# Reordered TensorEngine accumulation with deferred low-part matmuls, a moved half-transpose, and resequenced prologue gathers and scratch writes

A Trainium2 kernel in raw Bass, reviewed for correctness before it was run.

## The reference

~~~python
import numpy as np
import jax
import jax.numpy as jnp
def _softmax(x, axis=-1):
    return jax.nn.softmax(x, axis=axis)
def _gelu(x):
    return jax.nn.gelu(x, approximate=True)
def _silu(x):
    return jax.nn.silu(x)
def _sigmoid(x):
    return jax.nn.sigmoid(x)
def _layernorm(x, axis=-1, eps=1e-05):
    m = jnp.mean(x, axis=axis, keepdims=True)
    v = jnp.var(x, axis=axis, keepdims=True)
    return (x - m) / jnp.sqrt(v + eps)
def _scatter_add(tgt, idx, src, axis=0):
    return tgt.at[idx].add(src)
def _segment_sum(src, seg, n):
    return jax.ops.segment_sum(src, seg, n)
kernel_name = 'mk_dlrm_tower_d1_rec_r8_1bdcd7'
def setup_inputs(seed: int=0):
    np.random.seed(seed)
    _w = jnp.asarray
    def _rec_inputs():
        import jax
        import jax.numpy as jnp
        _tk = jax.random.key(seed)
        dense_ctx = jax.random.normal(jax.random.fold_in(_tk, 190), (1024, 16), jnp.float32)
        ids = jnp.stack([jax.random.randint(jax.random.fold_in(_tk, 200 + f), (1024,), 0, v, jnp.int32) for f, v in enumerate([1250, 1250, 12500, 1000, 12500, 1000, 1000, 1250, 1000, 12500, 1250, 1250, 1000, 12500, 1000, 1000, 12500, 1250, 1000, 1250, 12500, 125000, 1000, 12500, 12500, 1250, 12500, 1250, 12500, 125000, 125000, 12500, 125000, 125000, 1250, 12500, 125000, 125000, 12500])], axis=1)
        tbl_0 = 0.05 * jax.random.normal(jax.random.fold_in(_tk, 500 + 0), (1250, 16), jnp.float32)
        tbl_1 = 0.05 * jax.random.normal(jax.random.fold_in(_tk, 500 + 1), (1250, 16), jnp.float32)
        tbl_2 = 0.05 * jax.random.normal(jax.random.fold_in(_tk, 500 + 2), (12500, 16), jnp.float32)
        tbl_3 = 0.05 * jax.random.normal(jax.random.fold_in(_tk, 500 + 3), (1000, 16), jnp.float32)
        tbl_4 = 0.05 * jax.random.normal(jax.random.fold_in(_tk, 500 + 4), (12500, 16), jnp.float32)
        tbl_5 = 0.05 * jax.random.normal(jax.random.fold_in(_tk, 500 + 5), (1000, 16), jnp.float32)
        tbl_6 = 0.05 * jax.random.normal(jax.random.fold_in(_tk, 500 + 6), (1000, 16), jnp.float32)
        tbl_7 = 0.05 * jax.random.normal(jax.random.fold_in(_tk, 500 + 7), (1250, 16), jnp.float32)
        tbl_8 = 0.05 * jax.random.normal(jax.random.fold_in(_tk, 500 + 8), (1000, 16), jnp.float32)
        tbl_9 = 0.05 * jax.random.normal(jax.random.fold_in(_tk, 500 + 9), (12500, 16), jnp.float32)
        tbl_10 = 0.05 * jax.random.normal(jax.random.fold_in(_tk, 500 + 10), (1250, 16), jnp.float32)
        tbl_11 = 0.05 * jax.random.normal(jax.random.fold_in(_tk, 500 + 11), (1250, 16), jnp.float32)
        tbl_12 = 0.05 * jax.random.normal(jax.random.fold_in(_tk, 500 + 12), (1000, 16), jnp.float32)
        tbl_13 = 0.05 * jax.random.normal(jax.random.fold_in(_tk, 500 + 13), (12500, 16), jnp.float32)
        tbl_14 = 0.05 * jax.random.normal(jax.random.fold_in(_tk, 500 + 14), (1000, 16), jnp.float32)
        tbl_15 = 0.05 * jax.random.normal(jax.random.fold_in(_tk, 500 + 15), (1000, 16), jnp.float32)
        tbl_16 = 0.05 * jax.random.normal(jax.random.fold_in(_tk, 500 + 16), (12500, 16), jnp.float32)
        tbl_17 = 0.05 * jax.random.normal(jax.random.fold_in(_tk, 500 + 17), (1250, 16), jnp.float32)
        tbl_18 = 0.05 * jax.random.normal(jax.random.fold_in(_tk, 500 + 18), (1000, 16), jnp.float32)
        tbl_19 = 0.05 * jax.random.normal(jax.random.fold_in(_tk, 500 + 19), (1250, 16), jnp.float32)
        tbl_20 = 0.05 * jax.random.normal(jax.random.fold_in(_tk, 500 + 20), (12500, 16), jnp.float32)
        tbl_21 = 0.05 * jax.random.normal(jax.random.fold_in(_tk, 500 + 21), (125000, 16), jnp.float32)
        tbl_22 = 0.05 * jax.random.normal(jax.random.fold_in(_tk, 500 + 22), (1000, 16), jnp.float32)
        tbl_23 = 0.05 * jax.random.normal(jax.random.fold_in(_tk, 500 + 23), (12500, 16), jnp.float32)
        tbl_24 = 0.05 * jax.random.normal(jax.random.fold_in(_tk, 500 + 24), (12500, 16), jnp.float32)
        tbl_25 = 0.05 * jax.random.normal(jax.random.fold_in(_tk, 500 + 25), (1250, 16), jnp.float32)
        tbl_26 = 0.05 * jax.random.normal(jax.random.fold_in(_tk, 500 + 26), (12500, 16), jnp.float32)
        tbl_27 = 0.05 * jax.random.normal(jax.random.fold_in(_tk, 500 + 27), (1250, 16), jnp.float32)
        tbl_28 = 0.05 * jax.random.normal(jax.random.fold_in(_tk, 500 + 28), (12500, 16), jnp.float32)
        tbl_29 = 0.05 * jax.random.normal(jax.random.fold_in(_tk, 500 + 29), (125000, 16), jnp.float32)
        tbl_30 = 0.05 * jax.random.normal(jax.random.fold_in(_tk, 500 + 30), (125000, 16), jnp.float32)
        tbl_31 = 0.05 * jax.random.normal(jax.random.fold_in(_tk, 500 + 31), (12500, 16), jnp.float32)
        tbl_32 = 0.05 * jax.random.normal(jax.random.fold_in(_tk, 500 + 32), (125000, 16), jnp.float32)
        tbl_33 = 0.05 * jax.random.normal(jax.random.fold_in(_tk, 500 + 33), (125000, 16), jnp.float32)
        tbl_34 = 0.05 * jax.random.normal(jax.random.fold_in(_tk, 500 + 34), (1250, 16), jnp.float32)
        tbl_35 = 0.05 * jax.random.normal(jax.random.fold_in(_tk, 500 + 35), (12500, 16), jnp.float32)
        tbl_36 = 0.05 * jax.random.normal(jax.random.fold_in(_tk, 500 + 36), (125000, 16), jnp.float32)
        tbl_37 = 0.05 * jax.random.normal(jax.random.fold_in(_tk, 500 + 37), (125000, 16), jnp.float32)
        tbl_38 = 0.05 * jax.random.normal(jax.random.fold_in(_tk, 500 + 38), (12500, 16), jnp.float32)
        _rk = jax.random.fold_in(_tk, 7)
        W_top1 = 0.0606339 * jax.random.normal(jax.random.fold_in(_tk, 801), (272, 512), jnp.float32)
        W_top2 = 0.0441942 * jax.random.normal(jax.random.fold_in(_tk, 802), (512, 256), jnp.float32)
        W_top3 = 0.0625 * jax.random.normal(jax.random.fold_in(_tk, 803), (256, 1), jnp.float32)
        b_top1 = jnp.zeros((512,), jnp.float32)
        b_top2 = jnp.zeros((256,), jnp.float32)
        return (dense_ctx, ids, tbl_0, tbl_1, tbl_2, tbl_3, tbl_4, tbl_5, tbl_6, tbl_7, tbl_8, tbl_9, tbl_10, tbl_11, tbl_12, tbl_13, tbl_14, tbl_15, tbl_16, tbl_17, tbl_18, tbl_19, tbl_20, tbl_21, tbl_22, tbl_23, tbl_24, tbl_25, tbl_26, tbl_27, tbl_28, tbl_29, tbl_30, tbl_31, tbl_32, tbl_33, tbl_34, tbl_35, tbl_36, tbl_37, tbl_38, W_top1, b_top1, W_top2, b_top2, W_top3)
    dense_ctx, ids, tbl_0, tbl_1, tbl_2, tbl_3, tbl_4, tbl_5, tbl_6, tbl_7, tbl_8, tbl_9, tbl_10, tbl_11, tbl_12, tbl_13, tbl_14, tbl_15, tbl_16, tbl_17, tbl_18, tbl_19, tbl_20, tbl_21, tbl_22, tbl_23, tbl_24, tbl_25, tbl_26, tbl_27, tbl_28, tbl_29, tbl_30, tbl_31, tbl_32, tbl_33, tbl_34, tbl_35, tbl_36, tbl_37, tbl_38, W_top1, b_top1, W_top2, b_top2, W_top3 = _rec_inputs()
    def _L0_rec_setup():
        import jax, jax.numpy as jnp
        import numpy as np
        B, F0, D = (256, 39, 16)
        LAYER_SIZES = [128, 128, 128]
        key = jax.random.key(seed)
        ks = jax.random.split(key, 1 + 2 * len(LAYER_SIZES))
        inputs = jax.random.normal(ks[0], (B, F0, D), dtype=jnp.float32)
        out = {'inputs': inputs}
        field_nums = [F0]
        for i, size in enumerate(LAYER_SIZES):
            fk = field_nums[-1]
            fan_in = F0 * fk
            scale = np.sqrt(2.0 / (fan_in + size)).astype(np.float32)
            out[f'w{i}'] = jax.random.normal(ks[1 + 2 * i], (F0, fk, size), dtype=jnp.float32) * scale
            out[f'b{i}'] = jnp.zeros((size,), dtype=jnp.float32)
            field_nums.append(size // 2)
        return out
    _L0_rec_all = _L0_rec_setup()
    _L0_rec_in = {k: v for k, v in _L0_rec_all.items() if k in ('w0', 'w1', 'w2', 'b0', 'b1', 'b2')}
    del _L0_rec_all
    return {'dense_ctx': dense_ctx, 'ids': ids, 'tbl_0': tbl_0, 'tbl_1': tbl_1, 'tbl_2': tbl_2, 'tbl_3': tbl_3, 'tbl_4': tbl_4, 'tbl_5': tbl_5, 'tbl_6': tbl_6, 'tbl_7': tbl_7, 'tbl_8': tbl_8, 'tbl_9': tbl_9, 'tbl_10': tbl_10, 'tbl_11': tbl_11, 'tbl_12': tbl_12, 'tbl_13': tbl_13, 'tbl_14': tbl_14, 'tbl_15': tbl_15, 'tbl_16': tbl_16, 'tbl_17': tbl_17, 'tbl_18': tbl_18, 'tbl_19': tbl_19, 'tbl_20': tbl_20, 'tbl_21': tbl_21, 'tbl_22': tbl_22, 'tbl_23': tbl_23, 'tbl_24': tbl_24, 'tbl_25': tbl_25, 'tbl_26': tbl_26, 'tbl_27': tbl_27, 'tbl_28': tbl_28, 'tbl_29': tbl_29, 'tbl_30': tbl_30, 'tbl_31': tbl_31, 'tbl_32': tbl_32, 'tbl_33': tbl_33, 'tbl_34': tbl_34, 'tbl_35': tbl_35, 'tbl_36': tbl_36, 'tbl_37': tbl_37, 'tbl_38': tbl_38, 'W_top1': W_top1, 'b_top1': b_top1, 'W_top2': W_top2, 'b_top2': b_top2, 'W_top3': W_top3, 'L0_rec_w0': _L0_rec_in['w0'], 'L0_rec_w1': _L0_rec_in['w1'], 'L0_rec_w2': _L0_rec_in['w2'], 'L0_rec_b0': _L0_rec_in['b0'], 'L0_rec_b1': _L0_rec_in['b1'], 'L0_rec_b2': _L0_rec_in['b2']}
def reference(dense_ctx, ids, tbl_0, tbl_1, tbl_2, tbl_3, tbl_4, tbl_5, tbl_6, tbl_7, tbl_8, tbl_9, tbl_10, tbl_11, tbl_12, tbl_13, tbl_14, tbl_15, tbl_16, tbl_17, tbl_18, tbl_19, tbl_20, tbl_21, tbl_22, tbl_23, tbl_24, tbl_25, tbl_26, tbl_27, tbl_28, tbl_29, tbl_30, tbl_31, tbl_32, tbl_33, tbl_34, tbl_35, tbl_36, tbl_37, tbl_38, W_top1, b_top1, W_top2, b_top2, W_top3, L0_rec_w0, L0_rec_w1, L0_rec_w2, L0_rec_b0, L0_rec_b1, L0_rec_b2):
    import jax
    import jax.numpy as jnp
    def _L0_rec_ref(inputs, w0, w1, w2, b0, b1, b2):
        import jax, jax.numpy as jnp
        import numpy as np
        B, F0, D = (256, 39, 16)
        LAYER_SIZES = [128, 128, 128]
        x0 = inputs
        xk = inputs
        params = [(w0, b0), (w1, b1), (w2, b2)]
        n_layers = len(params)
        direct = []
        for idx, (W, b) in enumerate(params):
            z = jnp.einsum('bhd,bkd,hks->bsd', x0, xk, W) + b[None, :, None]
            z = jax.nn.relu(z)
            if idx != n_layers - 1:
                half = z.shape[1] // 2
                xk = z[:, :half, :]
                direct.append(z[:, half:, :])
            else:
                direct.append(z)
        logit = jnp.sum(jnp.concatenate(direct, axis=1), axis=-1)
        return logit
    e = jnp.stack([tbl_0[ids[:, 0]], tbl_1[ids[:, 1]], tbl_2[ids[:, 2]], tbl_3[ids[:, 3]], tbl_4[ids[:, 4]], tbl_5[ids[:, 5]], tbl_6[ids[:, 6]], tbl_7[ids[:, 7]], tbl_8[ids[:, 8]], tbl_9[ids[:, 9]], tbl_10[ids[:, 10]], tbl_11[ids[:, 11]], tbl_12[ids[:, 12]], tbl_13[ids[:, 13]], tbl_14[ids[:, 14]], tbl_15[ids[:, 15]], tbl_16[ids[:, 16]], tbl_17[ids[:, 17]], tbl_18[ids[:, 18]], tbl_19[ids[:, 19]], tbl_20[ids[:, 20]], tbl_21[ids[:, 21]], tbl_22[ids[:, 22]], tbl_23[ids[:, 23]], tbl_24[ids[:, 24]], tbl_25[ids[:, 25]], tbl_26[ids[:, 26]], tbl_27[ids[:, 27]], tbl_28[ids[:, 28]], tbl_29[ids[:, 29]], tbl_30[ids[:, 30]], tbl_31[ids[:, 31]], tbl_32[ids[:, 32]], tbl_33[ids[:, 33]], tbl_34[ids[:, 34]], tbl_35[ids[:, 35]], tbl_36[ids[:, 36]], tbl_37[ids[:, 37]], tbl_38[ids[:, 38]]], axis=1)
    z = _L0_rec_ref(e, L0_rec_w0, L0_rec_w1, L0_rec_w2, L0_rec_b0, L0_rec_b1, L0_rec_b2)
    z = z.reshape(z.shape[0], -1)
    h = jnp.concatenate([z, dense_ctx], axis=1)
    h = jnp.maximum(h @ W_top1 + b_top1, 0.0)
    h = jnp.maximum(h @ W_top2 + b_top2, 0.0)
    y = h @ W_top3
    return y
_drawn_inputs = setup_inputs
def setup_inputs(seed=0):
    import zlib
    import numpy as np
    out = dict(_drawn_inputs(seed))
    spreads = {'b_top1': (0.0, 2.0),
     'b_top2': (0.0, 2.0),
     'L0_rec_b0': (0.0, 0.343),
     'L0_rec_b1': (0.0, 0.53),
     'L0_rec_b2': (0.0, 0.8)}
    factors = {'tbl_0': 8.0,
     'tbl_1': 8.0,
     'tbl_2': 8.0,
     'tbl_3': 8.0,
     'tbl_4': 8.0,
     'tbl_5': 8.0,
     'tbl_6': 8.0,
     'tbl_7': 8.0,
     'tbl_8': 8.0,
     'tbl_9': 8.0,
     'tbl_10': 8.0,
     'tbl_11': 8.0,
     'tbl_12': 8.0,
     'tbl_13': 8.0,
     'tbl_14': 8.0,
     'tbl_15': 8.0,
     'tbl_16': 8.0,
     'tbl_17': 8.0,
     'tbl_18': 8.0,
     'tbl_19': 8.0,
     'tbl_20': 8.0,
     'tbl_21': 8.0,
     'tbl_22': 8.0,
     'tbl_23': 8.0,
     'tbl_24': 8.0,
     'tbl_25': 8.0,
     'tbl_26': 8.0,
     'tbl_27': 8.0,
     'tbl_28': 8.0,
     'tbl_29': 8.0,
     'tbl_30': 8.0,
     'tbl_31': 8.0,
     'tbl_32': 8.0,
     'tbl_33': 8.0,
     'tbl_34': 8.0,
     'tbl_35': 8.0,
     'tbl_36': 8.0,
     'tbl_37': 8.0,
     'tbl_38': 8.0,
     'L0_rec_w0': 8.0,
     'L0_rec_w1': 6.23,
     'L0_rec_w2': 4.903,
     'dense_ctx': 8.0}
    for name, (base, spread) in spreads.items():
        noise = np.random.default_rng([zlib.crc32(name.encode()), seed]).standard_normal(out[name].shape)
        drawn = base * np.exp(spread * noise) if base else spread * noise
        out[name] = jnp.asarray(drawn.astype(out[name].dtype))
    for name, factor in factors.items():
        out[name] = (out[name] * factor).astype(out[name].dtype)
    return out
~~~

## The kernel before

This version passed the check below.

~~~python
import concourse.bass as bass
from concourse import mybir
from contextlib import ExitStack
BATCH, FIELDS, DIM = 1024, 39, 16
LAYER = 128
NEXT = LAYER // 2
BLOCK = 64
BLOCKS = BATCH // BLOCK
COLS = BLOCK * DIM
BANK = 512
PAIRS = (FIELDS + 1) // 2
SHIFTS = FIELDS // 2 + 1
PER = 3
T0 = -(-SHIFTS // PER)
T1 = -(-FIELDS * NEXT // 128)
ROWS0 = PER * FIELDS
LAST0 = (SHIFTS - PER * (T0 - 1)) * FIELDS
SROWS = FIELDS + SHIFTS - 1
COPIES = 8
STEP = 2 * T1 + T0
QUADS = T1 // 4
TOP1, TOP2 = 512, 256
HALF = DIM // 2
KINDS = ["GFDGFFF", "GFDGF" * 4, "GFDGF" * 4]
TILES = [len(k) for k in KINDS]
SPLITS = [[t for t, k in enumerate(ks) if k != "F"] for ks in KINDS]
FULLS = [[t for t, k in enumerate(ks) if k == "F"] for ks in KINDS]
SPLIT_AT = [0, len(SPLITS[0]), len(SPLITS[0]) + len(SPLITS[1])]
FULL_AT = [0, len(FULLS[0]), len(FULLS[0]) + len(FULLS[1])]
N_SPLIT = sum(map(len, SPLITS))
N_FULL = sum(map(len, FULLS))
PRODS, PARTS = 4, 3
ORDER = [(1, t) for t in range(T1)] + [(0, t) for t in range(T0)] + [(2, t) for t in range(T1)]
L1, L0, L2 = 0, T1, T1 + T0
KIND = [KINDS[l][t] for l, t in ORDER]
def rows(l, t):
    if l == 0:
        return ROWS0 if t < T0 - 1 else LAST0
    return 128 if t < T1 - 1 else FIELDS * NEXT - 128 * (T1 - 1)
PROLOGUE = -1
LAST = BLOCKS - 1
def is_step(n, m):
    return isinstance(n, int) and n == m
def executed(n):
    js = range(L0, L2) if is_step(n, PROLOGUE) else range(STEP)
    return [j for j in js if not (is_step(n, LAST) and L0 <= j < L2)]
def reached(n, j, kinds):
    of_step = sum(k in kinds for k in KIND)
    if is_step(n, PROLOGUE):
        return sum(KIND[i] in kinds for i in range(L0, j + 1))
    prologue = sum(k in kinds for k in KINDS[0])
    if j < 0:
        return n * of_step + prologue - sum(k in kinds for k in KIND[STEP + j + 1:])
    return n * of_step + prologue + sum(KIND[i] in kinds for i in executed(n) if i <= j)
def earlier(n, j):
    return [i for i in reversed(executed(n)) if i < j] + list(range(-1, -STEP - 1, -1))
def product_slot(j):
    return j % PRODS
def product_before(n, j):
    return next(i for i in earlier(n, j) if product_slot(i % STEP) == product_slot(j))
def part_slot(j):
    return sum(k != "F" for k in KIND[:j]) % PARTS
def parts_before(n, j):
    return next(i for i in earlier(n, j) if KIND[i] != "F" and part_slot(i % STEP) == part_slot(j))
def build(nc, ids, base, table, w0, w0t, w1, w2, b0, b1, b2, dense, wt1, bt1, wt2, bt2, wt3, out):
    f32, f32r, i32 = mybir.dt.float32, mybir.dt.float32r, mybir.dt.int32
    ALU = mybir.AluOpType
    ACT = mybir.ActivationFunctionType
    AX = mybir.AxisListType
    scratch = nc.dram_tensor("x0_scratch", [BLOCKS, SROWS, COPIES, COLS], f32, kind="Internal").ap()
    ROW = COPIES * COLS
    with ExitStack() as ctx:
        def sb(name, shape, dt=f32):
            return ctx.enter_context(nc.sbuf_tensor(name, shape, dt))
        def ps(name):
            return ctx.enter_context(nc.psum_tensor(name, [128, COLS], f32))
        def sem(name):
            return ctx.enter_context(nc.semaphore(name))
        rows_idx = sb("rows_idx", [128, BLOCKS * PAIRS], i32)
        base_sb = sb("base_sb", [128, BLOCKS * PAIRS], i32)
        block_idx = [sb(f"block_idx{p}", [128, PAIRS], i32) for p in range(2)]
        emb = [sb(f"emb{p}", [128, PAIRS * DIM]) for p in range(2)]
        ident = sb("ident", [128, 128])
        x0T = sb("x0T", [PAIRS, 2, COLS])
        x0_stack = sb("x0_stack", [ROWS0, COLS])
        x0_rot = sb("x0_rot", [128, T0, COLS])
        spread = sb("spread", [128, T1, COLS])
        prod = sb("prod", [128, PRODS, COLS])
        hi = sb("hi", [128, PARTS, COLS], f32r)
        lo = sb("lo", [128, PARTS, COLS], f32r)
        direct01 = sb("direct01", [128, COLS])
        direct2 = sb("direct2", [128, COLS])
        logit01 = sb("logit01", [128, BLOCK + BATCH])
        logit2 = sb("logit2", [128, BLOCK + BATCH])
        wfull = sb("wfull", [128, N_FULL, LAYER])
        whi = sb("whi", [128, N_SPLIT, LAYER], f32r)
        wlo = sb("wlo", [128, N_SPLIT, LAYER], f32r)
        bias = sb("bias", [LAYER, 3])
        wt3_sb = sb("wt3_sb", [128, TOP2 // 128])
        bt1_sb = sb("bt1_sb", [128, TOP1 // 128])
        bt2_sb = sb("bt2_sb", [128, TOP2 // 128])
        acc = [ps("acc0"), ps("acc1")]
        xk = [ps("xk0"), ps("xk1")]
        STAGED = 5
        stage = spread[:, T1 - STAGED:T1, :].rearrange("p t c -> p (t c)").rearrange("p (w s) -> p w s", s=LAYER)
        w_stage = stage[:, 0:N_SPLIT, :]
        w0f_stage = stage[:, N_SPLIT:N_SPLIT + len(FULLS[0]), :]
        w0t_stage = stage[:, N_SPLIT + len(FULLS[0]):N_SPLIT + len(FULLS[0]) + T0, :]
        wt1_sb = x0_rot[:, 0, :].rearrange("p (t n) -> p t n", n=TOP1)
        wt2_sb = x0_rot[:, 1, :].rearrange("p (t n) -> p t n", n=TOP2)
        dense_sb = x0_rot[0:DIM, 2, 0:BATCH]
        wt1d_sb = x0_rot[0:DIM, 3, 0:TOP1]
        top1 = spread[:, 0:TOP1 // 128, :]
        top2 = spread[:, TOP1 // 128:TOP1 // 128 + TOP2 // 128, :]
        y_sb = spread[0:1, 6, :]
        ids_loaded = sem("ids_loaded")
        idx_added = sem("idx_added")
        idx_ready = sem("idx_ready")
        rows_gathered = [sem(f"rows_gathered{p}") for p in range(2)]
        ident_zero = sem("ident_zero")
        ident_ready = sem("ident_ready")
        half_transposed = sem("half_transposed")
        half_copied = sem("half_copied")
        first_written = sem("first_written")
        replicas_written = sem("replicas_written")
        pairs_loaded = sem("pairs_loaded")
        spread_loaded = [sem(f"spread_loaded{q}") for q in range(QUADS)]
        w0_loaded = sem("w0_loaded")
        w0_cleared = sem("w0_cleared")
        w0_summed = sem("w0_summed")
        w12_loaded = sem("w12_loaded")
        whi_ready = sem("whi_ready")
        wlo_ready = sem("wlo_ready")
        top_loaded = sem("top_loaded")
        bias_loaded = sem("bias_loaded")
        product_ready = sem("product_ready")
        hi_ready = sem("hi_ready")
        lo_ready_d = sem("lo_ready_d")
        lo_ready_g = sem("lo_ready_g")
        tile_used = sem("tile_used")
        z_evacuated = [sem(f"z{l}_evacuated") for l in range(3)]
        direct2_cleared = sem("direct2_cleared")
        direct01_summed = sem("direct01_summed")
        direct2_summed = sem("direct2_summed")
        top1_done = sem("top1_done")
        top1_ready = sem("top1_ready")
        top2_done = sem("top2_done")
        top2_ready = sem("top2_ready")
        y_done = sem("y_done")
        y_ready = sem("y_ready")
        y_stored = sem("y_stored")
        block = ctx.enter_context(nc.Block())
        def each_step(eng, step):
            with eng.Fori(0, BLOCKS // 2 - 1) as g:
                step(2 * g, 0)
                step(2 * g + 1, 1)
            step(LAST - 1, 0)
            step(LAST, 1)
        def past_end(n, ahead):
            return isinstance(n, int) and n + ahead > LAST
        def accumulator(l, parity):
            return acc[1 - parity if l == 0 else parity]
        @block.sync
        def _(sp):
            def load_weights():
                n = len(SPLITS[0])
                sp.dma_start(w_stage[0:ROWS0, 0:n, :], w0[:, 0:n, :]).then_inc(w0_loaded, 16)
                sp.dma_start(w0f_stage[0:ROWS0, 0:len(FULLS[0]) - 1, :], w0[:, n:T0 - 1, :]).then_inc(w0_loaded, 16)
                sp.dma_start(w0f_stage[0:LAST0, len(FULLS[0]) - 1, :], w0[0:LAST0, T0 - 1, :]).then_inc(w0_loaded, 16)
                sp.dma_start(w0t_stage[0:ROWS0, 1:T0 - 1, :], w0t[:, 1:T0 - 1, :]).then_inc(w0_loaded, 16)
                sp.dma_start(w0t_stage[0:LAST0, T0 - 1, :], w0t[0:LAST0, T0 - 1, :]).then_inc(w0_loaded, 16)
                sp.wait_ge(w0_cleared, 1)
                sp.dma_start(w0t_stage[FIELDS:ROWS0, 0, :], w0t[FIELDS:ROWS0, 0, :]).then_inc(w0_loaded, 16)
                for l, b in enumerate((b0, b1, b2)):
                    sp.dma_start(bias[:, l:l + 1], b).then_inc(bias_loaded, 16)
                for l, w in ((1, w1), (2, w2)):
                    n, f = len(SPLITS[l]), len(FULLS[l]) - 1
                    sp.dma_start(w_stage[:, SPLIT_AT[l]:SPLIT_AT[l] + n, :],
                                 w[0:n * 128, :].rearrange("(t p) s -> p t s", p=128)).then_inc(w12_loaded, 16)
                    sp.dma_start(wfull[:, FULL_AT[l]:FULL_AT[l] + f, :],
                                 w[n * 128:(n + f) * 128, :].rearrange("(t p) s -> p t s", p=128)
                                 ).then_inc(w12_loaded, 16)
                    sp.dma_start(wfull[0:rows(l, T1 - 1), FULL_AT[l] + f, :],
                                 w[(n + f) * 128:FIELDS * NEXT, :]).then_inc(w12_loaded, 16)
            def load_top():
                sp.dma_start(wt1_sb[0:NEXT, 0, :], wt1[NEXT:2 * NEXT, :]).then_inc(top_loaded, 16)
                sp.dma_start(wt1_sb[NEXT:128, 0, :], wt1[0:NEXT, :]).then_inc(top_loaded, 16)
                sp.dma_start(wt1_sb[:, 1, :], wt1[128:256, :]).then_inc(top_loaded, 16)
                sp.dma_start(wt1d_sb, wt1[256:256 + DIM, :]).then_inc(top_loaded, 16)
                sp.dma_start(wt2_sb, wt2.rearrange("(t p) n -> p t n", p=128)).then_inc(top_loaded, 16)
                sp.dma_start(wt3_sb[:, :], wt3).then_inc(top_loaded, 16)
                sp.dma_start(bt1_sb[:, :], bt1).then_inc(top_loaded, 16)
                sp.dma_start(bt2_sb[:, :], bt2).then_inc(top_loaded, 16)
                sp.dma_start(dense_sb, dense).then_inc(top_loaded, 16)
            def write_scratch(m):
                sp.wait_ge(half_copied, 2 * m + 2)
                sp.nop(nofuse=True)
                for p in range(2):
                    sp.dma_start(scratch[m, p * PAIRS:(p + 1) * PAIRS, 0, :], x0T[:, p, :]).then_inc(first_written, 16)
                sp.dma_start(scratch[m, FIELDS + 1:SROWS, 0, :],
                             x0T[1:SROWS - FIELDS, 0, :]).then_inc(first_written, 16)
                for p in range(2):
                    sp.dma_start(scratch[m, p * PAIRS:(p + 1) * PAIRS, 1:COPIES, :],
                                 x0T[:, p:p + 1, :].to_broadcast([PAIRS, COPIES - 1, COLS])
                                 ).then_inc(replicas_written, 16)
            def scratch_ap(m, offset, dims):
                return bass.AP(scratch.tensor, m * (SROWS * ROW) + offset, dims)
            def load_pairs(m):
                sp.wait_ge(first_written, 48 * m + 48)
                sp.nop(nofuse=True)
                for r in range(PER):
                    tiles = T0 if PER * (T0 - 1) + r < SHIFTS else T0 - 1
                    sp.dma_start(x0_stack[r * FIELDS:(r + 1) * FIELDS, :],
                                 scratch_ap(m, 0, [[ROW, FIELDS], [1, COLS]])).then_inc(pairs_loaded, 16)
                    sp.dma_start(x0_rot[r * FIELDS:(r + 1) * FIELDS, 0:tiles, :],
                                 scratch_ap(m, r * ROW, [[ROW, FIELDS], [PER * ROW, tiles], [1, COLS]])
                                 ).then_inc(pairs_loaded, 16)
            def load_spread(m, t):
                n = rows(1, t) // (128 // (2 * COPIES))
                sp.dma_start(spread[0:rows(1, t), t, :],
                             scratch_ap(m, 2 * t * ROW, [[COLS, n], [0, 128 // (2 * COPIES)], [1, COLS]])
                             ).then_inc(spread_loaded[t // 4], 16)
            sp.dma_start(rows_idx[:, :], ids).then_inc(ids_loaded, 16)
            sp.dma_start(base_sb[:, :], base).then_inc(ids_loaded, 16)
            load_weights()
            write_scratch(0)
            load_pairs(0)
            sp.wait_ge(replicas_written, 32)
            for t in range(T1):
                if t == T1 - STAGED:
                    sp.wait_ge(wlo_ready, 3)
                load_spread(0, t)
            write_scratch(1)
            sp.wait_ge(product_ready, T0)
            load_pairs(1)
            def step(n, parity):
                if not past_end(n, 2):
                    write_scratch(n + 2)
                    sp.wait_ge(product_ready, reached(n, L0 + T0 - 1, "FDG"))
                    load_pairs(n + 2)
                elif not past_end(n, 1):
                    sp.wait_ge(product_ready, reached(n, L0 + T0 - 1, "FDG"))
                    load_top()
                if not past_end(n, 1):
                    sp.wait_ge(replicas_written, 32 * n + 64)
                    sp.nop(nofuse=True)
                    for t in range(T1):
                        sp.wait_ge(product_ready, reached(n, L2 + t, "FDG"))
                        load_spread(n + 1, t)
            each_step(sp, step)
            sp.wait_ge(y_ready, 2)
            sp.dma_start(out.rearrange("b o -> o b"), y_sb).then_inc(y_stored, 16)
            sp.wait_ge(y_stored, 16)
        @block.gpsimd
        def _(pool):
            def take_indices(m, parity, reuse=True):
                if reuse:
                    pool.wait_ge(rows_gathered[parity], 8 * PAIRS * (m - parity))
                pool.nop(nofuse=True)
                nc.gpsimd.tensor_copy(block_idx[parity][:, :], rows_idx[:, bass.ds(m * PAIRS, PAIRS)]
                                      ).then_inc(idx_ready, 1)
                pool.wait_ge(idx_ready, m + 1)
                if reuse:
                    pool.wait_ge(half_transposed, 2 * m - 2)
                pool.nop(nofuse=True)
            def gather(parity, start, stop):
                for i in range(start, stop):
                    pool.indirect_dma_start(
                        out=emb[parity][:, i * DIM:(i + 1) * DIM], out_offset=None, in_=table,
                        in_offset=bass.IndirectOffsetOnAxis(ap=block_idx[parity][:, i:i + 1], axis=0),
                    ).then_inc(rows_gathered[parity], 16)
            def subtract(n, j):
                r = rows(*ORDER[j])
                pool.wait_ge(hi_ready, reached(n, j, "DG"))
                nc.gpsimd.tensor_tensor(lo[0:r, part_slot(j), :], prod[0:r, product_slot(j), :],
                                        hi[0:r, part_slot(j), :].bitcast(f32), ALU.subtract).then_inc(lo_ready_g, 1)
            nc.gpsimd.memset(ident[:, :], 0.0).then_inc(ident_zero, 1)
            pool.wait_ge(ids_loaded, 32)
            nc.gpsimd.tensor_tensor(rows_idx[:, :], rows_idx[:, :], base_sb[:, :], ALU.add).then_inc(idx_added, 1)
            pool.wait_ge(idx_added, 1)
            take_indices(0, 0, reuse=False)
            gather(0, 0, PAIRS)
            pool.wait_ge(ident_zero, 1)
            nc.gpsimd.affine_select(out=ident[:, :], in_=ident[:, :], compare_op=ALU.not_equal, fill=1.0, base=0,
                                    pattern=[[-1, 128]], channel_multiplier=1).then_inc(ident_ready, 1)
            take_indices(1, 1, reuse=False)
            gather(1, 0, PAIRS // 2)
            at = PAIRS // 2
            for t in range(T0):
                if KINDS[0][t] == "G":
                    subtract(PROLOGUE, L0 + t)
                    gather(1, at, at + 2)
                    at += 2
            gather(1, at, PAIRS)
            take_indices(2, 0)
            def layer(n, at, kinds, m=None, parity=0, start=0, stop=0):
                tiles = [t for t, k in enumerate(kinds) if k == "G"]
                for i, t in enumerate(tiles):
                    subtract(n, at + t)
                    if m is not None:
                        gather(parity, start + i * (stop - start) // len(tiles),
                               start + (i + 1) * (stop - start) // len(tiles))
            layer(0, L1, KINDS[1], 2, 0, 0, PAIRS)
            layer(0, L0, KINDS[0])
            def step(n, parity):
                half = PAIRS // 2
                m = None if past_end(n, 3) else n + 3
                if m is not None:
                    take_indices(m, 1 - parity)
                layer(n, L2, KINDS[2], m, 1 - parity, 0, half)
                if not past_end(n, 1):
                    layer(n + 1, L1, KINDS[1], m, 1 - parity, half, PAIRS)
                if not past_end(n, 2):
                    layer(n + 1, L0, KINDS[0])
            with pool.Fori(0, (BLOCKS - 3) // 2) as g:
                step(2 * g, 0)
                step(2 * g + 1, 1)
            for n in range((BLOCKS - 3) // 2 * 2, BLOCKS):
                step(n, n % 2)
        @block.scalar
        def _(act):
            def copy_half(m, half, source, reuse=True):
                act.wait_ge(half_transposed, 2 * m + half + 1)
                if half == 0 and reuse:
                    act.wait_ge(first_written, 48 * m)
                    act.wait_ge(replicas_written, 32 * m)
                dst = x0T[:, :, half * HALF * BLOCK:(half + 1) * HALF * BLOCK].rearrange("i p (d s) -> i p d s", s=BLOCK)
                src = source[0:PAIRS, :].rearrange("i (d p s) -> i p d s", p=2, s=BLOCK)
                nc.scalar.activation(dst, src, ACT.Copy).then_inc(half_copied, 1)
            def relu(dst, src, l, first, last):
                return nc.scalar.activation(dst, src, ACT.Relu, bias=bias[first:last, l:l + 1])
            def evacuate(l, m, z, done, copied=None, reuse=True):
                if copied is not None:
                    act.wait_ge(half_copied, copied)
                act.wait_ge(tile_used, done)
                if l == 0:
                    relu(xk[0][0:NEXT, :], z[0:NEXT, :], 0, 0, NEXT)
                    relu(xk[0][NEXT:128, :], z[0:NEXT, :], 0, 0, NEXT)
                    if reuse:
                        act.wait_ge(direct01_summed, m)
                    last = relu(direct01[NEXT:128, :], z[NEXT:128, :], 0, NEXT, 128)
                elif l == 1:
                    relu(xk[1][0:NEXT, :], z[NEXT:128, :], 1, NEXT, 128)
                    relu(xk[1][NEXT:128, :], z[NEXT:128, :], 1, NEXT, 128)
                    last = relu(direct01[0:NEXT, :], z[0:NEXT, :], 1, 0, NEXT)
                else:
                    act.wait_ge(direct2_summed, m + 1)
                    last = relu(direct2[:, :], z[:, :], 2, 0, 128)
                last.then_inc(z_evacuated[l], 1)
            def round_hi(n, start, stop):
                for j in range(start, stop):
                    if KIND[j] != "F":
                        r = rows(*ORDER[j])
                        act.wait_ge(product_ready, reached(n, j, "FDG"))
                        if not is_step(n, PROLOGUE):
                            act.wait_ge(tile_used, reached(n, parts_before(n, j), "FDG"))
                        nc.scalar.activation(hi[0:r, part_slot(j), :], prod[0:r, product_slot(j), :],
                                             ACT.Copy).then_inc(hi_ready, 1)
            act.sem_inc(z_evacuated[2], 1)
            for l in range(3):
                act.wait_ge((w0_summed, w12_loaded, w12_loaded)[l], (1, 96, 96)[l])
                n, r = len(SPLITS[l]), rows(l, 0)
                nc.scalar.activation(whi[0:r, SPLIT_AT[l]:SPLIT_AT[l] + n, :],
                                     w_stage[0:r, SPLIT_AT[l]:SPLIT_AT[l] + n, :], ACT.Copy).then_inc(whi_ready, 1)
            act.wait_ge(bias_loaded, 48)
            copy_half(0, 0, xk[0], reuse=False)
            copy_half(0, 1, xk[0])
            round_hi(PROLOGUE, L0, L2)
            evacuate(0, 0, accumulator(0, 1), T0, copied=2, reuse=False)
            copy_half(1, 0, xk[1])
            copy_half(1, 1, xk[1])
            ahead = {l: SPLITS[l][PARTS - 1] + 1 for l in range(3)}
            round_hi(0, L1, L1 + ahead[1])
            def step(n, parity):
                z1, z0, z2 = (accumulator(l, parity) for l in (1, 0, 2))
                round_hi(n, L1 + ahead[1], L0)
                if past_end(n, 1):
                    evacuate(1, n, z1, reached(n, L0 - 1, "FDG"))
                    round_hi(n, L2, STEP)
                    evacuate(2, n, z2, reached(n, STEP - 1, "FDG"))
                    return
                round_hi(n, L0, L2)
                evacuate(1, n, z1, reached(n, L0 - 1, "FDG"), copied=4)
                if not past_end(n, 2):
                    copy_half(n + 2, 0, xk[0])
                round_hi(n, L2, L2 + ahead[2])
                if not past_end(n, 2):
                    copy_half(n + 2, 1, xk[0])
                evacuate(0, n + 1, z0, reached(n, L2 - 1, "FDG"), copied=None if past_end(n, 2) else 2 * n + 6)
                round_hi(n, L2 + ahead[2], STEP)
                round_hi(n + 1, L1, L1 + ahead[1])
                evacuate(2, n, z2, reached(n, STEP - 1, "FDG"))
            each_step(act, step)
            act.wait_ge(top_loaded, 9 * 16)
            halves = BATCH // BANK
            for c in range(halves):
                cols = slice(c * BANK, (c + 1) * BANK)
                for m in range(TOP1 // 128):
                    act.wait_ge(top1_done, c * (TOP1 // 128) + m + 1)
                    nc.scalar.activation(top1[:, m, cols], (acc + xk)[m][:, cols], ACT.Relu,
                                         bias=bt1_sb[:, m:m + 1]).then_inc(top1_ready, 1)
            for c in range(halves):
                cols = slice(c * BANK, (c + 1) * BANK)
                for m in range(TOP2 // 128):
                    act.wait_ge(top2_done, c * (TOP2 // 128) + m + 1)
                    nc.scalar.activation(top2[:, m, cols], acc[m][:, cols], ACT.Relu,
                                         bias=bt2_sb[:, m:m + 1]).then_inc(top2_ready, 1)
            for c in range(halves):
                cols = slice(c * BANK, (c + 1) * BANK)
                act.wait_ge(y_done, c + 1)
                nc.scalar.activation(y_sb[:, cols], xk[0][0:1, cols], ACT.Copy).then_inc(y_ready, 1)
        @block.vector
        def _(dve):
            nc.vector.memset(w0t_stage[:, 0, :], 0.0).then_inc(w0_cleared, 1)
            nc.vector.memset(direct2[:, :], 0.0).then_inc(direct2_cleared, 1)
            dve.wait_ge(direct2_cleared, 1)
            dve.wait_ge(w0_loaded, 6 * 16)
            n, f = len(SPLITS[0]), len(FULLS[0])
            nc.vector.tensor_tensor(wfull[0:ROWS0, 0:f - 1, :], w0f_stage[0:ROWS0, 0:f - 1, :],
                                    w0t_stage[0:ROWS0, n:T0 - 1, :], ALU.add)
            nc.vector.tensor_tensor(wfull[0:LAST0, f - 1, :], w0f_stage[0:LAST0, f - 1, :],
                                    w0t_stage[0:LAST0, T0 - 1, :], ALU.add)
            nc.vector.tensor_tensor(w_stage[0:ROWS0, 0:n, :], w_stage[0:ROWS0, 0:n, :],
                                    w0t_stage[0:ROWS0, 0:n, :], ALU.add).then_inc(w0_summed, 1)
            dve.wait_ge(w0_summed, 1)
            for l in range(3):
                dve.wait_ge(whi_ready, l + 1)
                part = slice(SPLIT_AT[l], SPLIT_AT[l] + len(SPLITS[l]))
                r = rows(l, 0)
                nc.vector.tensor_tensor(wlo[0:r, part, :], w_stage[0:r, part, :], whi[0:r, part, :].bitcast(f32),
                                        ALU.subtract).then_inc(wlo_ready, 1)
            def product(n, j):
                l, t = ORDER[j]
                r = rows(l, t)
                if not is_step(n, PROLOGUE) or j - L0 >= PRODS:
                    i = product_before(n, j)
                    if KIND[i] == "F":
                        dve.wait_ge(tile_used, reached(n, i, "FDG"))
                    elif KIND[i] == "D":
                        dve.wait_ge(lo_ready_d, reached(n, i, "D"))
                    else:
                        dve.wait_ge(lo_ready_g, reached(n, i, "G"))
                in0, in1 = (x0_stack[0:r, :], x0_rot[0:r, t, :]) if l == 0 else (spread[0:r, t, :], xk[l - 1][0:r, :])
                nc.vector.tensor_tensor(prod[0:r, product_slot(j), :], in0, in1, ALU.mult).then_inc(product_ready, 1)
            def subtract(n, j):
                r = rows(*ORDER[j])
                dve.wait_ge(hi_ready, reached(n, j, "DG"))
                nc.vector.tensor_tensor(lo[0:r, part_slot(j), :], prod[0:r, product_slot(j), :],
                                        hi[0:r, part_slot(j), :].bitcast(f32), ALU.subtract).then_inc(lo_ready_d, 1)
            DELAY = 2
            def tiles(n, start, stop):
                for j in range(start, stop):
                    l, t = ORDER[j]
                    if l == 0 and t == 0:
                        dve.wait_ge(pairs_loaded, 2 * PER * 16 * (n + 2))
                    if l > 0 and t == 0:
                        dve.wait_ge(z_evacuated[l - 1], n + 1)
                    if l == 1 and t % 4 == 0:
                        dve.wait_ge(spread_loaded[t // 4], 64 * n + 64)
                    product(n, j)
                    if j - DELAY >= start and KIND[j - DELAY] == "D":
                        subtract(n, j - DELAY)
                    if l == 1 and t == T1 // 2:
                        sum_direct2(n)
                    if l == 2 and t == 1:
                        sum_direct01(n)
                for j in range(stop - DELAY, stop):
                    if KIND[j] == "D":
                        subtract(n, j)
            def sum_over_d(dst, src, column):
                return nc.vector.tensor_reduce(dst[:, bass.ds(column, BLOCK)],
                                               src[:, :].rearrange("p (d s) -> p s d", d=DIM), AX.X, ALU.add)
            def sum_direct01(m):
                sum_over_d(logit01, direct01, BLOCK * m + BLOCK).then_inc(direct01_summed, 1)
            def sum_direct2(n):
                dve.wait_ge(z_evacuated[2], n + 1)
                sum_over_d(logit2, direct2, BLOCK * n).then_inc(direct2_summed, 1)
            tiles(PROLOGUE, L0, L2)
            def step(n, parity):
                if past_end(n, 1):
                    tiles(n, L1, L0)
                    tiles(n, L2, STEP)
                else:
                    tiles(n, L1, STEP)
            each_step(dve, step)
            sum_direct2(BLOCKS)
        @block.tensor
        def _(pe):
            def transpose_half(m, parity, half, target, reuse=True):
                if half == 0:
                    pe.wait_ge(rows_gathered[parity], 8 * PAIRS * (m + 2 - parity))
                if reuse:
                    pe.wait_ge(half_copied, 2 * m + half)
                by_dim = emb[parity][:, :].rearrange("p (i d) -> p d i", d=DIM)
                for i in range(HALF):
                    last = nc.tensor.transpose(target[0:PAIRS, i * 128:(i + 1) * 128],
                                               by_dim[:, half * HALF + i, :], ident[:, :])
                last.then_inc(half_transposed, 1)
            def contract(n, start, stop, z):
                for j in range(start, stop):
                    l, t = ORDER[j]
                    r = rows(l, t)
                    first, last = j == start, j == stop - 1
                    cols = [slice(c * BANK, (c + 1) * BANK) for c in range(COLS // BANK)]
                    if KIND[j] == "F":
                        w = FULL_AT[l] + FULLS[l].index(t)
                        pe.wait_ge(product_ready, reached(n, j, "FDG"))
                        for c in cols:
                            mm = nc.tensor.matmul(z[:, c], wfull[0:r, w, :], prod[0:r, product_slot(j), c],
                                                  start=first, stop=last)
                    else:
                        w = SPLIT_AT[l] + SPLITS[l].index(t)
                        slot = part_slot(j)
                        pe.wait_ge(hi_ready, reached(n, j, "DG"))
                        for c in cols:
                            nc.tensor.matmul(z[:, c], whi[0:r, w, :], hi[0:r, slot, c], start=first, stop=False)
                            nc.tensor.matmul(z[:, c], wlo[0:r, w, :], hi[0:r, slot, c], start=False, stop=False)
                        if KIND[j] == "D":
                            pe.wait_ge(lo_ready_d, reached(n, j, "D"))
                        else:
                            pe.wait_ge(lo_ready_g, reached(n, j, "G"))
                        for c in cols:
                            mm = nc.tensor.matmul(z[:, c], whi[0:r, w, :], lo[0:r, slot, c], start=False, stop=last)
                    mm.then_inc(tile_used, 1)
            pe.wait_ge(ident_ready, 1)
            transpose_half(0, 0, 0, xk[0], reuse=False)
            transpose_half(0, 0, 1, xk[0])
            pe.wait_ge(wlo_ready, 1)
            contract(PROLOGUE, L0, L2, accumulator(0, 1))
            transpose_half(1, 1, 0, xk[1])
            transpose_half(1, 1, 1, xk[1])
            pe.wait_ge(wlo_ready, 3)
            def step(n, parity):
                pe.wait_ge(z_evacuated[0], n + 1)
                contract(n, L1, L0, accumulator(1, parity))
                if not past_end(n, 2):
                    transpose_half(n + 2, parity, 0, xk[0])
                if not past_end(n, 1):
                    pe.wait_ge(z_evacuated[2], n + 1)
                    contract(n, L0, L2, accumulator(0, parity))
                if not past_end(n, 2):
                    transpose_half(n + 2, parity, 1, xk[0])
                pe.wait_ge(z_evacuated[1], n + 1)
                contract(n, L2, STEP, accumulator(2, parity))
            each_step(pe, step)
            pe.wait_ge(top_loaded, 9 * 16)
            halves = [slice(c * BANK, (c + 1) * BANK) for c in range(BATCH // BANK)]
            pe.wait_ge(z_evacuated[2], BLOCKS + 1)
            pe.wait_ge(direct01_summed, BLOCKS)
            for c, cols in enumerate(halves):
                if c == len(halves) - 1:
                    pe.wait_ge(direct2_summed, BLOCKS + 1)
                samples = slice(BLOCK + c * BANK, BLOCK + (c + 1) * BANK)
                for m in range(TOP1 // 128):
                    ms = slice(m * 128, (m + 1) * 128)
                    z = (acc + xk)[m][:, cols]
                    nc.tensor.matmul(z, wt1_sb[:, 0, ms], logit01[:, samples], start=True, stop=False)
                    nc.tensor.matmul(z, wt1_sb[:, 1, ms], logit2[:, samples], start=False, stop=False)
                    nc.tensor.matmul(z, wt1d_sb[:, ms], dense_sb[:, cols], start=False,
                                     stop=True).then_inc(top1_done, 1)
            for c, cols in enumerate(halves):
                for m in range(TOP2 // 128):
                    for k in range(TOP1 // 128):
                        pe.wait_ge(top1_ready, c * (TOP1 // 128) + max(k, m) + 1)
                        last = nc.tensor.matmul(acc[m][:, cols], wt2_sb[:, k, m * 128:(m + 1) * 128],
                                                top1[:, k, cols], start=(k == 0), stop=(k == TOP1 // 128 - 1))
                    last.then_inc(top2_done, 1)
            for c, cols in enumerate(halves):
                for k in range(TOP2 // 128):
                    pe.wait_ge(top2_ready, c * (TOP2 // 128) + k + 1)
                    last = nc.tensor.matmul(xk[0][0:1, cols], wt3_sb[:, k:k + 1], top2[:, k, cols],
                                            start=(k == 0), stop=(k == TOP2 // 128 - 1))
                last.then_inc(y_done, 1)
def kernel(**inputs):
    import numpy as np
    import concourse.bacc as bacc
    from concourse import mybir as mb
    from concourse.bass_utils import run_bass_kernel_spmd
    def a(name):
        return np.asarray(inputs[name])
    field = (np.arange(2)[:, None] * PAIRS + np.arange(PAIRS)[None, :]) % FIELDS
    ids = a("ids").reshape(BLOCKS, BLOCK, FIELDS)[:, :, field]
    ids = ids.transpose(2, 1, 0, 3).reshape(128, BLOCKS * PAIRS)
    start = np.cumsum([0] + [a(f"tbl_{f}").shape[0] for f in range(FIELDS - 1)]).astype(np.int32)
    base = np.broadcast_to(start[field][:, None, None, :], (2, BLOCK, BLOCKS, PAIRS)).reshape(128, BLOCKS * PAIRS)
    row = np.arange(ROWS0)[:, None]
    h = row % FIELDS
    k = (h + PER * np.array(SPLITS[0] + FULLS[0])[None, :] + row // FIELDS) % FIELDS
    w0 = a("L0_rec_w0")
    def by_tile(w, l):
        w = w.reshape(FIELDS * NEXT, LAYER)
        return np.concatenate([w[t * 128:(t + 1) * 128] for t in SPLITS[l] + FULLS[l]])
    w1 = a("L0_rec_w1")
    b1 = a("L0_rec_b1")
    arrays = {
        "ids": ids,
        "base": base,
        "table": np.concatenate([a(f"tbl_{f}") for f in range(FIELDS)]),
        "w0": w0[h, k],
        "w0t": w0[k, h],
        "w1": by_tile(np.concatenate([w1[:, :, NEXT:], w1[:, :, :NEXT]], axis=2), 1),
        "w2": by_tile(a("L0_rec_w2"), 2),
        "b0": a("L0_rec_b0").reshape(LAYER, 1),
        "b1": np.concatenate([b1[NEXT:], b1[:NEXT]]).reshape(LAYER, 1),
        "b2": a("L0_rec_b2").reshape(LAYER, 1),
        "dense": a("dense_ctx").T,
        "wt1": a("W_top1"),
        "bt1": a("b_top1").reshape(TOP1 // 128, 128).T,
        "wt2": a("W_top2"),
        "bt2": a("b_top2").reshape(TOP2 // 128, 128).T,
        "wt3": a("W_top3").reshape(TOP2 // 128, 128).T,
    }
    arrays = {n: np.ascontiguousarray(v) for n, v in arrays.items()}
    nc = bacc.Bacc("TRN2", target_bir_lowering=False, num_devices=1, dynamic_dma_scratch_size=4096)
    aps = [nc.dram_tensor(n, v.shape, mb.dt.from_np(v.dtype), kind="ExternalInput").ap() for n, v in arrays.items()]
    out = nc.dram_tensor("out", (BATCH, 1), mb.dt.float32, kind="ExternalOutput").ap()
    build(nc, *aps, out)
    r = run_bass_kernel_spmd(nc, [arrays], core_ids=[0])
    return r.results[0]["out"]
~~~

## The change

The change removes stalls on the TensorEngine by issuing a split tile's high-part products at once and its low-part product only after the next tile's first matmuls, so that the wait for the subtraction is hidden. The second half of the next embedding transpose moves into the layer-2 contraction, where its copy wait is covered. The sync engine loads the pair tiles before it writes the scratch replicas. The prologue issues all of block 1's gathers at once, starts block 2's earlier, and transposes the two halves of block 0 into different PSUM tensors.

~~~diff
--- before.py
+++ after.py
@@ -191,15 +191,16 @@
                 sp.dma_start(wt3_sb[:, :], wt3).then_inc(top_loaded, 16)
                 sp.dma_start(bt1_sb[:, :], bt1).then_inc(top_loaded, 16)
                 sp.dma_start(bt2_sb[:, :], bt2).then_inc(top_loaded, 16)
                 sp.dma_start(dense_sb, dense).then_inc(top_loaded, 16)
-            def write_scratch(m):
+            def write_first(m):
                 sp.wait_ge(half_copied, 2 * m + 2)
                 sp.nop(nofuse=True)
                 for p in range(2):
                     sp.dma_start(scratch[m, p * PAIRS:(p + 1) * PAIRS, 0, :], x0T[:, p, :]).then_inc(first_written, 16)
                 sp.dma_start(scratch[m, FIELDS + 1:SROWS, 0, :],
                              x0T[1:SROWS - FIELDS, 0, :]).then_inc(first_written, 16)
+            def write_replicas(m):
                 for p in range(2):
                     sp.dma_start(scratch[m, p * PAIRS:(p + 1) * PAIRS, 1:COPIES, :],
                                  x0T[:, p:p + 1, :].to_broadcast([PAIRS, COPIES - 1, COLS])
                                  ).then_inc(replicas_written, 16)
@@ -222,23 +223,26 @@
                              ).then_inc(spread_loaded[t // 4], 16)
             sp.dma_start(rows_idx[:, :], ids).then_inc(ids_loaded, 16)
             sp.dma_start(base_sb[:, :], base).then_inc(ids_loaded, 16)
             load_weights()
-            write_scratch(0)
+            write_first(0)
             load_pairs(0)
+            write_replicas(0)
             sp.wait_ge(replicas_written, 32)
             for t in range(T1):
                 if t == T1 - STAGED:
                     sp.wait_ge(wlo_ready, 3)
                 load_spread(0, t)
-            write_scratch(1)
+            write_first(1)
             sp.wait_ge(product_ready, T0)
             load_pairs(1)
+            write_replicas(1)
             def step(n, parity):
                 if not past_end(n, 2):
-                    write_scratch(n + 2)
+                    write_first(n + 2)
                     sp.wait_ge(product_ready, reached(n, L0 + T0 - 1, "FDG"))
                     load_pairs(n + 2)
+                    write_replicas(n + 2)
                 elif not past_end(n, 1):
                     sp.wait_ge(product_ready, reached(n, L0 + T0 - 1, "FDG"))
                     load_top()
                 if not past_end(n, 1):
@@ -283,25 +287,19 @@
             pool.wait_ge(ident_zero, 1)
             nc.gpsimd.affine_select(out=ident[:, :], in_=ident[:, :], compare_op=ALU.not_equal, fill=1.0, base=0,
                                     pattern=[[-1, 128]], channel_multiplier=1).then_inc(ident_ready, 1)
             take_indices(1, 1, reuse=False)
-            gather(1, 0, PAIRS // 2)
-            at = PAIRS // 2
-            for t in range(T0):
-                if KINDS[0][t] == "G":
-                    subtract(PROLOGUE, L0 + t)
-                    gather(1, at, at + 2)
-                    at += 2
-            gather(1, at, PAIRS)
+            gather(1, 0, PAIRS)
             take_indices(2, 0)
             def layer(n, at, kinds, m=None, parity=0, start=0, stop=0):
                 tiles = [t for t, k in enumerate(kinds) if k == "G"]
                 for i, t in enumerate(tiles):
                     subtract(n, at + t)
                     if m is not None:
                         gather(parity, start + i * (stop - start) // len(tiles),
                                start + (i + 1) * (stop - start) // len(tiles))
-            layer(0, L1, KINDS[1], 2, 0, 0, PAIRS)
+            layer(PROLOGUE, L0, KINDS[0], 2, 0, 0, 4)
+            layer(0, L1, KINDS[1], 2, 0, 4, PAIRS)
             layer(0, L0, KINDS[0])
             def step(n, parity):
                 half = PAIRS // 2
                 m = None if past_end(n, 3) else n + 3
@@ -363,9 +361,9 @@
                 nc.scalar.activation(whi[0:r, SPLIT_AT[l]:SPLIT_AT[l] + n, :],
                                      w_stage[0:r, SPLIT_AT[l]:SPLIT_AT[l] + n, :], ACT.Copy).then_inc(whi_ready, 1)
             act.wait_ge(bias_loaded, 48)
             copy_half(0, 0, xk[0], reuse=False)
-            copy_half(0, 1, xk[0])
+            copy_half(0, 1, xk[1])
             round_hi(PROLOGUE, L0, L2)
             evacuate(0, 0, accumulator(0, 1), T0, copied=2, reuse=False)
             copy_half(1, 0, xk[1])
             copy_half(1, 1, xk[1])
@@ -495,37 +493,53 @@
                 for i in range(HALF):
                     last = nc.tensor.transpose(target[0:PAIRS, i * 128:(i + 1) * 128],
                                                by_dim[:, half * HALF + i, :], ident[:, :])
                 last.then_inc(half_transposed, 1)
-            def contract(n, start, stop, z):
+            def contract(n, start, stop, z, between=None):
+                columns = [slice(c * BANK, (c + 1) * BANK) for c in range(COLS // BANK)]
+                def multiply(j, weights, part, first, last):
+                    r = rows(*ORDER[j])
+                    for c in columns:
+                        for i, w in enumerate(weights):
+                            mm = nc.tensor.matmul(z[:, c], w[0:r], part[0:r, c], start=first and i == 0,
+                                                  stop=last and i == len(weights) - 1)
+                    return mm
+                def lo_part(j, tiles):
+                    l, t = ORDER[j]
+                    w = SPLIT_AT[l] + SPLITS[l].index(t)
+                    if KIND[j] == "D":
+                        pe.wait_ge(lo_ready_d, reached(n, j, "D"))
+                    else:
+                        pe.wait_ge(lo_ready_g, reached(n, j, "G"))
+                    multiply(j, [whi[:, w, :]], lo[:, part_slot(j), :], False, False).then_inc(tile_used, tiles)
+                assert KIND[stop - 1] == "F"
+                late = None
                 for j in range(start, stop):
                     l, t = ORDER[j]
-                    r = rows(l, t)
-                    first, last = j == start, j == stop - 1
-                    cols = [slice(c * BANK, (c + 1) * BANK) for c in range(COLS // BANK)]
+                    if j == stop - 1 and late is not None:
+                        lo_part(late, 1)
+                        late = None
                     if KIND[j] == "F":
                         w = FULL_AT[l] + FULLS[l].index(t)
                         pe.wait_ge(product_ready, reached(n, j, "FDG"))
-                        for c in cols:
-                            mm = nc.tensor.matmul(z[:, c], wfull[0:r, w, :], prod[0:r, product_slot(j), c],
-                                                  start=first, stop=last)
+                        mm = multiply(j, [wfull[:, w, :]], prod[:, product_slot(j), :], j == start, j == stop - 1)
+                        if late is None:
+                            mm.then_inc(tile_used, 1)
+                        else:
+                            lo_part(late, 2)
+                            late = None
                     else:
                         w = SPLIT_AT[l] + SPLITS[l].index(t)
-                        slot = part_slot(j)
                         pe.wait_ge(hi_ready, reached(n, j, "DG"))
-                        for c in cols:
-                            nc.tensor.matmul(z[:, c], whi[0:r, w, :], hi[0:r, slot, c], start=first, stop=False)
-                            nc.tensor.matmul(z[:, c], wlo[0:r, w, :], hi[0:r, slot, c], start=False, stop=False)
-                        if KIND[j] == "D":
-                            pe.wait_ge(lo_ready_d, reached(n, j, "D"))
-                        else:
-                            pe.wait_ge(lo_ready_g, reached(n, j, "G"))
-                        for c in cols:
-                            mm = nc.tensor.matmul(z[:, c], whi[0:r, w, :], lo[0:r, slot, c], start=False, stop=last)
-                    mm.then_inc(tile_used, 1)
+                        multiply(j, [whi[:, w, :], wlo[:, w, :]], hi[:, part_slot(j), :], j == start, False)
+                        if late is not None:
+                            lo_part(late, 1)
+                        late = j
+                    if between and between[0] == j:
+                        between[1]()
             pe.wait_ge(ident_ready, 1)
             transpose_half(0, 0, 0, xk[0], reuse=False)
-            transpose_half(0, 0, 1, xk[0])
+            transpose_half(0, 0, 1, xk[1], reuse=False)
             pe.wait_ge(wlo_ready, 1)
             contract(PROLOGUE, L0, L2, accumulator(0, 1))
             transpose_half(1, 1, 0, xk[1])
             transpose_half(1, 1, 1, xk[1])
@@ -537,12 +551,11 @@
                     transpose_half(n + 2, parity, 0, xk[0])
                 if not past_end(n, 1):
                     pe.wait_ge(z_evacuated[2], n + 1)
                     contract(n, L0, L2, accumulator(0, parity))
-                if not past_end(n, 2):
-                    transpose_half(n + 2, parity, 1, xk[0])
                 pe.wait_ge(z_evacuated[1], n + 1)
-                contract(n, L2, STEP, accumulator(2, parity))
+                contract(n, L2, STEP, accumulator(2, parity), None if past_end(n, 2) else
+                         (L2 + 1, lambda: transpose_half(n + 2, parity, 1, xk[0])))
             each_step(pe, step)
             pe.wait_ge(top_loaded, 9 * 16)
             halves = [slice(c * BANK, (c + 1) * BANK) for c in range(BATCH // BANK)]
             pe.wait_ge(z_evacuated[2], BLOCKS + 1)
~~~

## The check

The check is the build for the chip, then a run in the instruction-level simulator with its race detector on. The run must end, and the outputs must be finite and agree with the reference within bounds. The ways it can end:

A. it passes
B. a data race: two accesses to the same memory (SBUF, PSUM or DRAM) that nothing orders, a PSUM bank conflict among them
C. a semaphore race: a wait that different increments can meet, or an increment or clear that is not ordered with a wait and can change what the wait sees
D. deadlock or hang: instructions wait on each other for ever, whether the build finds the cycle, the simulator stops, or the run times out
E. NaN or inf turns up in an output or on the way
F. wrong values: finite, but they differ from the reference by more than the check allows
G. a read of memory that was never written or still holds another tile's data, or an access out of bounds
H. the build refuses the kernel: no space, an operand or instruction that the hardware rules do not allow, or a check of the builder such as low-precision accumulation
I. the chip stops the program with an error

## The review, before the run

**`tile_used` with deferred low parts.** This carries the most risk, because ACT and DVE reuse `hi`, `lo` and `prod` slots on this count.
- For `GFDGF` the PE runs hi0, F1, lo0 (+2 → 2), hi2, hi3, lo2 (+1 → 3), F4, lo3 (+2 → 5).
- In the final group the last F is handled by `if j == stop - 1 and late is not None: lo_part(late, 1)`, then F adds 1. That is also 5.
- `GFDGFFF` passes through 2, 3, 5, 6, 7, which matches the `T0` wait in `evacuate`.
- At each value v, exactly the first v tiles are finished, so no slot is freed early. A step totals 20+7+20 = 47, as `reached` assumes.
- A wait for tile 0 alone is met by the jump to 2, which is late but safe.

**Deadlock from the deferral.**
- lo2 now sits behind hi3. hi3 needs product 3, which needs the previous F's `tile_used`, already passed.
- lo2 needs the DVE subtract that follows product 4. For its `prod` slot, product 4 needs only `lo_ready_g` of tile 0.
- lo3 sits behind F4, which needs product 4 only.
- `hi` slot reuse is three splits back: 5←0, 7←2, 8←3. Each of those low parts is issued before the PE needs the new high part.
- The layer edges hold: 20←15, 22←17, 23←18, 27←20, 30←23. Product 26 waits for D22, whose subtract follows product 24.
- The next step's product 2 waits for tile 46, which needs no later `hi`.
- The last step skips L0, and `executed` covers that.

**Transpose inside L2.**
- It runs after tile 28, once lo27 is issued.
- ACT needs only products 27, 29 and 30 and the freed L0 part slots before `copy_half(n + 2, 1, xk[0])`, so there is no cycle.
- The PE waits `half_copied` ≥ 2n+5, which ACT has already posted with half 0.
- `xk[0]` is then rewritten by `evacuate(0, n + 1, …)`, which waits 2n+6.
- DVE's reads of `xk[0]` ended before L1's last F, through `product_ready`.
- The accumulators occupy other PSUM banks, so the transposes' start flags do not clear their bits. The Trainium skill's PSUM page limits that clearing to the bank written.

**Prologue.**
- Half 1 of block 0 goes to the unused `xk[1]`. ACT copies from `xk[1]` after `half_transposed` ≥ 2, and block 1's transpose waits `half_copied` ≥ 2.
- `take_indices(2, 0)` now precedes the prologue subtracts. It needs `rows_gathered[0]` ≥ 320 and `half_transposed` ≥ 2, and neither depends on a subtract.
- Block 2's gathers cover 0–2 and 2–4, then eight pairs from 4 to 20. That is all 20, so `rows_gathered[0]` reaches 640.

**Scratch order.**
- `write_replicas` follows `write_first`'s `half_copied` wait on the same engine.
- `x0T` is rewritten only after `first_written` ≥ 48m and `replicas_written` ≥ 32m.
- `load_pairs` reads copy 0 and the replicas write copies 1–7. The two were already unordered with each other before the change.
- Block n+2's replicas cannot satisfy the wait for block n+1's. They follow `half_copied` 2n+6, and ACT's copy behind that had already waited `replicas_written` ≥ 32(n+2).
- The replica issue needs step n's L0 products, which come before the copy of block n+3.
- `load_spread` is still behind both write semaphores.

**Accumulation flags and operands.**
- `start` is set only on the first whi·hi matmul of each bank. `stop` is set only on the last F, enforced by `assert KIND[stop - 1] == "F"`.
- Row slices `w[0:r]` and `part[0:r, c]` keep 117, 78 and 64 rows, so no unwritten rows are read.
- The products are the same terms in a slightly different order, so the numerics hold.

**Least trust.** This goes to `.then_inc(tile_used, tiles)` with 2 on a compute instruction, together with the partial index `w[0:r]`. A builder could object to either. The increment sits on the second column's matmul, apart from the wait before the first, and nothing shown forbids it.

Chances: A 85%, B 4%, C 2%, D 3%, E 0.5%, F 1.5%, G 0.5%, H 3%, I 0.5%.

Forecast: A

## The result

The version passed the check.

## Why

The build and the run passed, with the race detector on. No run with a part left out is shown, so what follows rests on counting in the code.

**Deferred low parts.**
- `tile_used` guards the `prod` slots of F tiles and the slots of `hi`, and through ACT's wait also those of `lo`. Within `GFDGF` the PE order is hi0, F1, lo0 (+2), hi2, hi3, lo2 (+1), F4, lo3 (+2). The count passes 2, 3, 5.
- At each of these values the first so many tiles are wholly issued. The increment sits on the last matmul of `lo_part`. It also covers the F before it, because matmuls complete in program order, as the Trainium skill's page "TensorE: Matmul & The Clock Gate" states.
- Had F1's own matmul carried the 2, product 5 and hi5 could go ahead before the PE had finished lo0. Pool's subtract for tile 5 would then write `lo` slot 0 with nothing ordering it against the PE's read (not run).

**End of a contraction.** `if j == stop - 1 and late is not None:` puts the pending low part before the last F, so `stop` stays on the last matmul. `assert KIND[stop - 1] == "F"` keeps that true.

**The moved transpose.**
- In the PE's code order it stands after tile L2+1 and before tile L2+2. In ACT's order, `round_hi(n, L2, L2 + ahead[2])` with `ahead[2]` = 4 covers the splits up to L2+3. `copy_half(n + 2, 1, xk[0])` and the remaining rounding come after it.
- Suppose the trigger were `L2 + 5`. On the PE, the `hi_ready` wait of tile L2+5 would stand before the transpose. On ACT, the `half_transposed` wait would stand before the rounding of that tile. Each would wait for the other for ever (not run).
- `xk[0]` is protected by `pe.wait_ge(half_copied, 2 * m + half)` before the transpose, and by `copied` = 2n+6 before the next evacuation into it. The open accumulation is in an `acc` tensor, in other banks.

**Prologue.**
- Half 1 of block 0 goes to `xk[1]` on both engines. Block 1's first transpose waits for `half_copied` ≥ 2. Had ACT kept reading `xk[0]`, it would have copied half 0 twice and given wrong values (not run).
- Block 2's gathers are 2·2 and 8·2, which is 20, so `rows_gathered[0]` goes from 320 to 640. Starting the second range at 5 would stop it at 624, and the wait for block 2 would never end (not run).

**Scratch.**
- `load_pairs` reads copy 0 and `write_replicas` writes copies 1 to 7. The bytes are disjoint, and the two were unordered in the earlier passing version as well.
- `x0T` stays whole until both writes end, by `act.wait_ge(first_written, 48 * m)` and `act.wait_ge(replicas_written, 32 * m)`.
- Had `write_replicas(0)` been placed below `sp.wait_ge(replicas_written, 32)`, SP would wait for increments that it had not yet issued (not run).

The pass does not show whether the reordering saves time, how much slack any wait has, or which waits are strictly needed.

## On a chip

The code raises `tile_used` by 2 from one matmul, while the Trainium skill's page "Trainium Kernel Development and Optimization" lists compute semaphores as incrementing by 1. The build and the simulator accepted the 2, and whether a chip counts it the same way is open, since no chip run is shown.

## The review in hindsight

The forecast was right. The deciding step was the count under `tile_used`: "At each value v, exactly the first v tiles are finished, so no slot is freed early." The review built this from the real order of low and high parts, including the final group and `GFDGFFF`. It then placed the moved transpose against ACT's own order of rounding and copying, which rules out a cycle between the PE and ACT.

There is one real flaw. On `.then_inc(tile_used, tiles)` the review wrote "nothing shown forbids it". The listed constraint that compute semaphores go up by 1 speaks against a 2, so that clause was too strong, although the review had rightly named the increment as a point of least trust. The build accepted the 2, so the forecast did not suffer.

The review also names the increment's place on the second column's matmul. It does not say why that covers the preceding F tile, which has no increment of its own. The reason is in-order completion of matmuls, and the whole count depends on it.

## What to carry to other kernels

When work on one engine is deferred past the next item, write out the semaphore's value after each instruction. Check that every value it takes still means that all earlier items are finished, including the last group of the loop.

When an instruction moves to a later place on one engine, compare its new neighbours with the other engine's program order, since a wait on either side of it can close a cycle. In this kernel one increment stands for several matmuls because matmuls complete in program order; check that this holds before relying on it elsewhere.
